# A change to a kernel

A Trainium2 kernel in raw Bass. Each change is traced through the code before it is run; then its result is given, and at the end why.

## The inputs

The reference program's inputs, by name, type and shape:

~~~text
x: float32 [4, 512, 512]
ctx_1024: float32 [4, 512, 256]
g_xattn: float32 [4]
g_ffn: float32 [4]
L0_xattn_in_proj_w: float32 [512, 256]
L0_xattn_conv_w: float32 [512, 1, 4]
L0_xattn_conv_b: float32 [512]
L0_xattn_x_proj_w: float32 [48, 512]
L0_xattn_dt_proj_w: float32 [512, 16]
L0_xattn_dt_proj_b: float32 [512]
L0_xattn_A_log: float32 [512, 16]
L0_xattn_D: float32 [512]
L0_ffn_w_gate: float32 [512, 2048]
L0_ffn_w_up: float32 [512, 2048]
L0_ffn_w_down: float32 [2048, 512]
L1_xattn_Wq: float32 [128, 256]
L1_xattn_bq: float32 [128]
L1_xattn_Wk: float32 [128, 256]
L1_xattn_bk: float32 [128]
L1_ffn_gate_w: float32 [1408, 512]
L1_ffn_up_w: float32 [1408, 512]
L1_ffn_down_w: float32 [512, 1408]
L1_ffn_gate_s: float32 [1408]
L1_ffn_up_s: float32 [1408]
L1_ffn_down_s: float32 [512]
L2_xattn_in_proj_w: float32 [512, 256]
L2_xattn_conv_w: float32 [512, 4]
L2_xattn_conv_b: float32 [512]
L2_xattn_x_proj_w: float32 [48, 512]
L2_xattn_dt_proj_w: float32 [512, 16]
L2_xattn_dt_proj_b: float32 [512]
L2_xattn_A_log: float32 [512, 16]
L2_xattn_D: float32 [512]
L2_ffn_gate_w: float32 [512, 1536]
L2_ffn_up_w: float32 [512, 1536]
L2_ffn_down_w: float32 [1536, 512]
L2_ffn_gate_scale: float32 [1536]
L2_ffn_up_scale: float32 [1536]
L2_ffn_down_scale: float32 [512]
L3_xattn_Wq: float32 [512, 2048]
L3_xattn_Wk: float32 [256, 2048]
L3_xattn_Wv: float32 [256, 2048]
L3_xattn_Wo: float32 [2048, 512]
L3_xattn_gq: float32 [128]
L3_xattn_gk: float32 [128]
L3_ffn_w1: float32 [2048, 512]
L3_ffn_b1: float32 [2048]
L3_ffn_gamma: float32 [2048]
L3_ffn_beta: float32 [2048]
L3_ffn_w2: float32 [512, 2048]
L3_ffn_b2: float32 [512]
~~~

## The kernel

This version passes the check below. Parts that the changes do not touch are left out, as marked.

~~~python
from contextlib import ExitStack
import numpy as np
import concourse.bass as bass
from concourse import mybir
P = 128
B, S, D = 4, 512, 512
CD = 256
NT = S // P
NK = D // P
CK = CD // P
EPS = 1e-5
F32 = mybir.dt.float32
BF16 = mybir.dt.bfloat16
I32 = mybir.dt.int32
ALU = mybir.AluOpType
ACT = mybir.ActivationFunctionType
AX = mybir.AxisListType
DI, DS, DC, DR = 512, 16, 4, 16
XP = DR + 2 * DS
NE = DI // P
NBC = 4
def mamba_tiles(last):
    names = []
    for n in range(DS):
# ... lines 25 to 42 stand in the diff
FIRST_TILES = {name: i for i, name in enumerate(
    [("in", 0, e) for e in range(NE)] + [("x", 0), ("c", 0), ("c", 1)] + [("dt", 0, e) for e in range(NE)])}
BATCH_TILES, LAST_TILES = mamba_tiles(False), mamba_tiles(True)
assert len(BATCH_TILES) % 4 == 0
GROUPS = {0: (4, 4, 4, 4), 1: (3, 3, 3, 2), 2: (3, 3, 3, 3)}
TILES = {s: sum(g) for s, g in GROUPS.items()}
TILE_COLS = 3 * D
SLOT = 4 * TILE_COLS
H, HD = 16, 128
HEAD_COLS = NK * HD + CK * 2 * HD
# ... lines 53 to 59 left out
def small_layout():
    at, n = {}, 0
    for m in (0, 1):
        for name, w in (("cw", NE * DC), ("cb", NE), ("dtb", NE), ("alog", NE * DS), ("dd", NE)):
# ... lines 64 to 77 left out
def flamingo(nc, x_d, ctx_d, small_d, rows_d, min_d, mdt_d, ffn_d, qk_d, head_d, wo_d, bit_d, out_d, stages=STAGES):
    with ExitStack() as stack:
# ... lines 80 to 95 left out
        mw = sb("mw", CK * DI + NE * XP + DI)
# ... lines 97 to 101 left out
        scratch = nc.dram_tensor("bc_scratch", (2 * B * 2 * DS, S), F32, kind="Internal").ap()
        ps = stack.enter_context(nc.psum_tensor("ps", [P, 8, 512], F32))
        def split(buf, *pieces):
            at, out = 0, []
            for n in pieces:
                out.append(buf[:, at:at + n])
                at += n
            assert at <= buf.shape[1], (at, buf.shape)
            return out
        def t3(ap, a):
            return ap.rearrange("p (a n) -> p a n", a=a)
# ... lines 113 to 122 left out
        def const(name):
            a, n = SMALL[name]
            return small[:, a:a + n]
        (m_h0, m_h1, m_delta, m_du, m_dA0, m_dA1, m_hT, m_zT, m_bcs, m_xd, m_cT, m_pad, m_diag) = split(
            arena[:, :], *[NE * S] * 8, NBC * S, S, NT * XP, NE * (S + DC - 1), NE * P)
        m_u, m_nd, m_e, m_w, m_u2, m_nd2 = split(ring, *[NE * S] * 6)
        m_next = ((m_u, m_nd), (m_u2, m_nd2))
        m_dA, m_h = (m_dA0, m_dA1), (m_h0, m_h1)
        m_bc = [m_bcs[:, i * S:(i + 1) * S] for i in range(NBC)]
        hT3, zT3, cT3 = t3(m_hT, NT), t3(m_zT, NT), t3(m_cT, NT)
# ... lines 133 to 162 left out
        def psb(bank, n=1):
            return ps[:, bank:bank + n, :].rearrange("p a n -> p (a n)").bitcast(BF16)
        small_loaded, rows_loaded, x_loaded = sem("small_loaded"), sem("rows_loaded"), sem("x_loaded")
        consts_ready, gates_ready, ident_ready = sem("consts_ready"), sem("gates_ready"), sem("ident_ready")
        x_done = sem("x_done")
# ... lines 168 to 170 left out
        ctx_loaded = sem("ctx_loaded")
        dve_chain, act_chain = sem("dve_chain"), sem("act_chain")
        mw_loaded = [sem("mw_loaded0"), sem("mw_loaded1")]
        tile_filled, tile_taken = sem("tile_filled"), sem("tile_taken")
# ... lines 175 to 177 left out
        sp_exp, sp_one, sp_corrected, sp_ln = sem("sp_exp"), sem("sp_one"), sem("sp_corrected"), sem("sp_ln")
        diag_ready = sem("diag_ready")
        zeros_added = sem("zeros_added")
        Du_ready, stash_ready, stash_stored, Du_summed = sem("Du_ready"), sem("stash_ready"), sem("stash_stored"), sem("Du_summed")
        delta_ready, dA_ready, scan_done, nsum_done = (
            sem("delta_ready"), sem("dA_ready"), sem("scan_done"), sem("nsum_done"))
# ... lines 184 to 225 left out
        STATES = DS // 2
# ... lines 227 to 234 left out
        def bc_row(m, b, i):
            return scratch[bass.ds(b * (2 * DS) + (m * (B * 2 * DS) + i), 1), :].partition_broadcast(P)
# ... lines 237 to 244 left out
        def batch_tiles(b, last):
            names = LAST_TILES if last else BATCH_TILES
            base = len(FIRST_TILES)
            def tile(*name):
                i = names[name]
                return b * len(BATCH_TILES) + (base + i), 4 + (base + i) % 4
            return tile
        def first_tiles(*name):
            i = FIRST_TILES[name]
            return i, 4 + i % 4
        class Chain:
# ... lines 256 to 269 left out
            def batches_peeled(self, n, n_last, body):
                self.start += self.k
                def counted(b, last):
                    self.it, self.n, self.k = b, n, 0
                    body(b, last)
                    assert self.k == (n_last if last else n), ("links of the body", last, self.k)
                batches(self.eng, counted)
                self.start, self.k, self.it = self.start + (B - 1) * n + n_last, 0, 0
        block = stack.enter_context(nc.Block())
        @block.sync
        def _(sp):
# ... lines 281 to 283 left out
            for m in range(2):
                sp.dma_start(mws[m][:, 0:MW], min_d[m * P:(m + 1) * P, :]).then_inc(mw_loaded[m], 16)
                sp.dma_start(wdt[m], mdt_d[m * DR:(m + 1) * DR, :]).then_inc(mw_loaded[m], 16)
            sp.dma_start(down_rows[:, :], rows_d[:, 8:8 + 2 * D].partition_broadcast(P)).then_inc(rows_loaded, 16)
            for b in range(B):
                sp.dma_start(t3(xres[:, b * NT * D:(b + 1) * NT * D], NT),
                             x_d[b * S:(b + 1) * S, :].rearrange("(t p) d -> p t d", p=P)).then_inc(x_loaded, 16)
# ... lines 291 to 293 left out
            def mamba(stage):
                def store_bc(m, b, xd):
                    rows = scratch[bass.ds(b * (2 * DS) + m * (B * 2 * DS), 2 * DS), :]
                    sp.wait_ge(tile_taken, xd + 1)
                    sp.dma_start(rows, m_xd[DR:XP, :]).then_inc(bc_stored[m], 16)
                store_bc(0, 0, first_tiles("x", 0)[0])
                def body(b, last):
                    tile = batch_tiles(b, last)
                    for n in range(DS):
                        row = bc_row(0, b, n)
                        if n == 0:
# ... lines 305 to 321 stand in the diff
                sp.wait_ge(x_done, B * stage)
                for b in range(B):
                    if b >= 2:
                        sp.wait_ge(g_y_ready, b - 1)
                        sp.wait_ge(g_tr, (b - 1) * NT)
                    if b == 0:
                        sp.wait_ge(s_y_stored, 2 * B * 16)
                    sp.dma_start(g_y[b % 2], stashed(2, b)).then_inc(g_loaded[b % 2], 16)
            def ffn(stage, s):
                def body(b):
                    at = 0
                    for g, n in enumerate(GROUPS[s]):
                        if g >= 2:
                            sp.wait_ge(up_done, b * TILES[s] + (TILE_BASE[s] + sum(GROUPS[s][:g - 1])))
                        elif not isinstance(b, int):
                            sp.wait_ge(up_done, b * TILES[s] + (TILE_BASE[s] - sum(GROUPS[s][g + 3:])))
                        elif s:
# ... lines 339 to 348 left out
                    if s == 1:
                        if not isinstance(b, int):
# ... lines 351 to 360 left out
            def attention1(stage):
                sp.wait_ge(x_done, B * stage)
                sp.dma_start(a_w, qk_d).then_inc(a_wloaded, 16)
                load_ctx(0, x_done, B * stage)
                with sp.Fori(1, B) as b:
                    load_ctx(b, a_qk, b * 2)
            def attention3(stage):
                sp.wait_ge(x_done, B * stage)
# ... lines 369 to 383 left out
            def bitnet(stage):
                sp.wait_ge(h_out_ready, B * H)
                for buf, name, arrived in ((b_b1, "b1", b_b1_loaded), (b_gamma, "gamma", b_rloaded),
                                           (b_beta, "beta", b_rloaded), (b_b2, "b2", b_rloaded)):
                    at, n = ROWS[name]
                    sp.dma_start(buf, rows_d[:, at:at + n].partition_broadcast(P)).then_inc(arrived, 16)
# ... lines 390 to 393 left out
            for b in range(B):
                if stages == 8:
                    sp.wait_ge(b_done, NT * (b + 1))
                else:
                    sp.wait_ge(x_done, B * (stages - 1) + b + 1)
# ... lines 399 to 402 left out
        def _(pool):
# ... lines 404 to 416 left out
            def feed_states(stage, s):
                pool.wait_ge(x_done, B * stage)
                if s == 0:
                    pool.wait_ge(stash_stored, B * 48)
# ... lines 421 to 424 left out
                def body(b, last):
# ... lines 426 to 432 left out
                    for j in range(STATES):
# ... lines 434 to 437 left out
                        pool.dma_start(s_C, bc_row(1, b, DS + n)).then_inc(s_C_loaded, 16)
# ... lines 439 to 448 left out
        def _(act):
            chain = Chain(act, act_chain)
            act.wait_ge(small_loaded, 32)
            nc.scalar.activation(gates[:, 8:16], gates[:, 0:8], ACT.Tanh).then_inc(gates_ready, 1)
            for m in range(2):
                nc.scalar.activation(const(("alog", m)), const(("alog", m)), ACT.Exp).then_inc(gates_ready, 1)
            act.wait_ge(consts_ready, 1)
            def take_lnT(stage, b):
                for k in range(NK):
                    act.wait_ge(tr_done, (b + B * LNT[stage]) * NK + (k + 1))
                    last = nc.scalar.activation(lnT3[:, k, :], ps[:, 4 + k, :], ACT.Copy)
                last.then_inc(lnT_ready, 1)
            def state_decay(s, b, j):
# ... lines 462 to 465 left out
                for e in range(NE):
                    last = nc.scalar.activation(t3(s_dA, NE)[:, e, 1:], t3(s_delta, NE)[:, e, 1:], ACT.Exp,
                                                scale=t3(const(("alog", 1)), NE)[:, e, n:n + 1])
                last.then_inc(s_dA_ready, 1)
            def mamba(stage):
                alog = t3(const(("alog", 0)), NE)
                delta3, e3 = t3(m_delta, NE), t3(m_e, NE)
                def take_inproj(m, f, tile):
                    if not (isinstance(f, int) and f == 0):
                        act.wait_ge(conv_done, f)
                    for e in range(NE):
                        i, bank = tile("in", m, e)
                        act.wait_ge(tile_filled, i + 1)
                        nc.scalar.activation(pad3[:, e, DC - 1:], ps[:, bank, :], ACT.Copy).then_inc(tile_taken, 1)
                def silu_u(f, m):
                    u3, cb = t3(m_next[m][0], NE), const(("cb", m))
                    act.wait_ge(conv_done, f + 1)
                    for e in range(NE):
                        last_u = nc.scalar.activation(u3[:, e, :], u3[:, e, :], ACT.Silu, bias=cb[:, e:e + 1])
                    last_u.then_inc(u_ready, 1)
                def take_xd(f, m, b, tile):
                    i, bank = tile("x", m)
                    act.wait_ge(tile_filled, i + 1)
                    if m:
                        act.wait_ge(bc_stored[0], b * 16 + 16)
                    elif not (isinstance(f, int) and f == 0):
                        act.wait_ge(bc_stored[1], b * 16)
                    nc.scalar.activation(m_xd[0:XP, :], ps[0:XP, bank, :], ACT.Copy).then_inc(tile_taken, 1)
                def take_c(tile):
                    for half in range(2):
                        i, bank = tile("c", half)
# ... lines 497 to 511 stand in the diff
                    nc.scalar.activation(m_w, m_w, ACT.Ln).then_inc(sp_ln, 1)
                def decay(n):
                    for e in range(NE):
                        last_a = nc.scalar.activation(t3(m_dA[n % 2], NE)[:, e, 1:], delta3[:, e, 1:], ACT.Exp,
                                                      scale=alog[:, e, n:n + 1])
                    last_a.then_inc(dA_ready, 1)
# ... lines 518 to 576 stand in the diff
                    if b >= 2:
                        act.wait_ge(g_y_ready, b - 1)
                    act.wait_ge(ln_ready, B * stage + b + 1)
                    nc.scalar.activation(g_z[b % 2], ln[:, :], ACT.Silu).then_inc(g_z_ready, 1)
            def ffn(stage, s):
                T = TILES[s]
                act.wait_ge(x_done, B * stage)
                take_lnT(stage, 0)
                def body(b, last):
                    state_decay(s, b, 0)
                    for t in range(T):
# ... lines 588 to 592 left out
                        scale = const(("gs", s))[:, t:t + 1] if s else 1.0
                        nc.scalar.activation(f_sg[t % 2], ps[:, 4 + 2 * (t % 2), :], ACT.Silu, scale=scale
# ... lines 595 to 602 left out
            def ffn8(stage):
                T, base = TILES[2], TILE_BASE[2]
                act.wait_ge(x_done, B * stage)
                take_lnT(stage, 0)
                def body(b, last):
                    for t in range(T):
                        act.wait_ge(gate_done, b * T + (base + t + 1))
                        act.wait_ge(h_ready, b * T + (base + max(t - 1, 0)))
                        nc.scalar.activation(e_sg[t % 2], ps[:, 4 + 2 * (t % 2), :], ACT.Silu,
                                             scale=const(("gs", 2))[:, t:t + 1]).then_inc(sg_ready, 1)
# ... lines 613 to 616 left out
            def attention1(stage):
                act.wait_ge(x_done, B * stage)
                P3, PT3 = t3(a_P, NT), t3(a_PT, NT)
                neg, total = stat[:, 64:68], stat[:, 68:72]
                def body(b, last):
                    act.wait_ge(x_done, b + B * stage)
                    take_lnT(stage, b)
                    act.wait_ge(a_qk, 2 * b + 1)
                    nc.scalar.activation(a_q, ps[:, 0, :], ACT.Identity, bias=const("bq")).then_inc(a_qk_ready, 1)
                    act.wait_ge(a_qk, 2 * b + 2)
                    nc.scalar.activation(a_k, ps[:, 1, :], ACT.Identity, bias=const("bk")).then_inc(a_qk_ready, 1)
# ... lines 628 to 632 left out
                    for k in range(NT):
                        act.wait_ge(a_tr, b * NT + (k + 1))
                        last_t = nc.scalar.activation(PT3[:, k, :], ps[:, k, :], ACT.Copy)
                    last_t.then_inc(a_PT_ready, 1)
                batches(act, body)
            def attention3(stage):
                P3, PT3 = t3(h_P, NT), t3(h_PT, NT)
                rs, nb, total, gqk = stat[:, 100:104], stat[:, 104:108], stat[:, 108:112], stat[:, 112:113]
                def take_kv(b, h):
# ... lines 642 to 644 left out
                    nc.scalar.activation(h_kv[h % 2], ps[:, 0:2, :], ACT.Copy).then_inc(h_kv_raw, 1)
                def take_q(b, h):
                    act.wait_ge(h_qp, b * H + (h + 1))
                    nc.scalar.activation(h_q, ps[:, 3, :], ACT.Copy)
                    nc.scalar.activation(h_sq, ps[:, 3, :], ACT.Square).then_inc(h_q_ready, 1)
                def take_kT(b, h):
                    act.wait_ge(h_ktr, b * H + (h + 1))
                    nc.scalar.activation(h_kT[h % 2], ps[:, 2, :], ACT.Copy, scale=gqk).then_inc(h_kT_ready, 1)
# ... lines 653 to 658 left out
                def body(b, last):
                    for h in range(H):
                        for t in range(NT):
                            act.wait_ge(h_max, (b * H + h) * NT + (t + 1))
                            nc.scalar.activation(P3[:, t, :], ps[:, 4 + t, :], ACT.Exp, bias=nb[:, t:t + 1],
                                                 scale=rs[:, t:t + 1], accum_out=total[:, t:t + 1]).then_inc(h_exp, 1)
# ... lines 665 to 667 left out
                        for k in range(NT):
                            act.wait_ge(h_tr, (b * H + h) * NT + (k + 1))
                            nc.scalar.activation(PT3[:, k, :], ps[:, 4 + k, :], ACT.Copy).then_inc(h_PT_ready, 1)
# ... lines 671 to 673 left out
                        nc.scalar.activation(h_out3[:, h, :], ps[:, 0, :], ACT.Copy).then_inc(h_out_ready, 1)
                    if not last:
                        start(b + 1)
                act.wait_ge(x_done, B * stage)
                start(0)
                batches(act, body)
            def bitnet(stage):
                dq1, sc2, rnd = stat[:, 116:120], stat[:, 132:134], stat[:, 134:135]
                def take_xqT(u):
                    act.wait_ge(b_xtr, u + 1)
                    act.wait_ge(b_mm1, u)
                    nc.scalar.activation(b_xqT, psb(4)[:, 0:D], ACT.Copy).then_inc(b_xT_ready, 1)
                def take_hqT(u):
                    act.wait_ge(b_htr, u + 1)
                    act.wait_ge(b_mm2, u)
                    nc.scalar.activation(b_hqT, psb(5, 2), ACT.Copy).then_inc(b_hT_ready, 1)
                def scale_up(u, j):
                    act.wait_ge(b_scale_ready, u + 1)
                    nc.scalar.activation(b_ga[j % 2], b_ga[j % 2], ACT.Identity, scale=sc2[:, j % 2:j % 2 + 1], bias=rnd
                                         ).then_inc(b_round, 1)
                def step(batch, j, first=False, left=B * NT):
                    u = batch * NT + j
                    if left > 1:
# ... lines 697 to 700 left out
                        nc.scalar.activation(b_ga[jn % 2], ps[:, 0:4, :], ACT.Gelu, scale=dq1[:, jn:jn + 1]
# ... lines 702 to 707 left out
                act.wait_ge(x_done, B * stage)
# ... lines 709 to 711 left out
                nc.scalar.activation(b_ga[0], ps[:, 0:4, :], ACT.Gelu, scale=dq1[:, 0:1]).then_inc(b_gelu, 1)
# ... lines 713 to 719 left out
        def _(pe):
# ... lines 721 to 731 left out
            def mamba(stage):
                u3, diag3 = t3(m_u, NE), t3(m_diag, NE)
                def free(i):
                    if not (isinstance(i, int) and i < 4):
                        pe.wait_ge(tile_taken, i - 3)
                def inproj(m, ctx_count, tile):
                    pe.wait_ge(ctx_loaded, ctx_count * 16)
                    for e in range(NE):
                        i, bank = tile("in", m, e)
                        free(i)
                        product(ps[:, bank, :], [(win[m][:, c, e * P:(e + 1) * P], ctx3[:, c, :]) for c in range(CK)]
                                ).then_inc(tile_filled, 1)
                def xproj(f, m, tile):
                    w3 = t3(m_next[m][0], NE)
                    i, bank = tile("x", m)
                    free(i)
                    pe.wait_ge(u_ready, f + 1)
                    product(ps[0:XP, bank, :], [(wxp[m][:, e, :], w3[:, e, :]) for e in range(NE)]).then_inc(tile_filled, 1)
                def turn_c(tile):
                    for half in range(2):
                        i, bank = tile("c", half)
                        for j in range(2):
                            t = 2 * half + j
# ... lines 755 to 763 stand in the diff
                def body(b, last):
                    tile = batch_tiles(b, last)
                    for n in range(DS):
                        h3 = t3(m_h[n % 2], NE)
                        pe.wait_ge(scan_done, b * DS + (n + 1))
                        for t in range(NT):
                            i, bank = tile("h", n, t)
                            free(i)
                            for e in range(NE):
                                mm = nc.tensor.transpose(ps[:, bank, e * P:(e + 1) * P], h3[:, e, t * P:(t + 1) * P], ident[:, :])
                            mm.then_inc(tile_filled, 1)
                        if n == 0:
                            pe.wait_ge(y_ready, b)
                        for t in range(NT):
                            pe.wait_ge(tile_taken, tile("h", n, t)[0] + 1)
                            mm = nc.tensor.matmul(ps[:, t, :], ident[:, :], hT3[:, t, :], start=(n == 0), stop=(n == DS - 1))
                        mm.then_inc(nsum_done, 1)
                        if n == 0:
                            for t in range(NT):
                                for e in range(NE):
                                    mm = nc.tensor.matmul(ps[:, t, e * P:(e + 1) * P], u3[:, e, t * P:(t + 1) * P],
                                                          diag3[:, e, :], start=False, stop=False)
# ... lines 786 to 798 stand in the diff
                                free(i)
# ... lines 800 to 819 stand in the diff
                for b in range(B):
                    y3 = t3(g_y[b % 2], NE)
                    pe.wait_ge(g_y_ready, b + 1)
                    if b < 2:
                        pe.wait_ge(x_done, B * stage)
                    else:
                        pe.wait_ge(x_done, B * stage + b - 1)
                    for t in range(NT):
                        for e in range(NE):
                            mm = nc.tensor.transpose(ps[:, 4 * (b % 2) + t, e * P:(e + 1) * P], y3[:, e, t * P:(t + 1) * P], ident[:, :])
                        mm.then_inc(g_tr, 1)
            def ffn(stage, s):
                T = TILES[s]
                pe.wait_ge(x_done, B * stage)
                transpose_ln(stage, 0)
                def body(b, last):
# ... lines 836 to 852 left out
                    def down(g):
# ... lines 854 to 861 left out
                        if g == 0:
                            pe.wait_ge(x_done, b + B * stage)
# ... lines 864 to 882 left out
            def ffn8(stage):
# ... lines 884 to 886 left out
                pe.wait_ge(x_done, B * stage)
                transpose_ln(stage, 0)
                def body(b, first, last):
# ... lines 890 to 901 left out
                    def down(g):
# ... lines 903 to 905 left out
                        if g == 0:
                            pe.wait_ge(x_done, b + B * stage)
# ... lines 908 to 931 left out
            def attention1(stage):
# ... lines 933 to 935 left out
                def body(b, last):
                    pe.wait_ge(x_done, b + B * stage)
# ... lines 938 to 956 left out
            def attention3(stage):
                P3, PT3 = t3(h_P, NT), t3(h_PT, NT)
                pe.wait_ge(h_wo_loaded, 16)
                def body(b, last):
# ... lines 961 to 997 left out
                    if isinstance(b, str):
# ... lines 999 to 1002 left out
                    for h in range(H):
                        pe.wait_ge(h_kT_ready, b * H + (h + 1))
                        if h == 0:
                            pe.wait_ge(x_done, b + B * stage)
# ... lines 1007 to 1036 left out
                pe.wait_ge(x_done, B * stage)
# ... lines 1038 to 1042 left out
            def bitnet(stage):
# ... lines 1044 to 1076 left out
                pe.wait_ge(x_done, B * stage)
# ... lines 1078 to 1093 left out
        def _(dve):
            v = nc.vector
            chain = Chain(dve, dve_chain)
            link = chain.link
            dve.wait_ge(gates_ready, 3)
            for m in range(2):
                v.tensor_scalar(const(("alog", m)), const(("alog", m)), -1.0, None, ALU.mult)
            v.memset(stat[:, 134:135], RND)
            gqk = v.tensor_tensor(stat[:, 112:113], const("gq"), const("gk"), ALU.mult)
            gqk.then_inc(consts_ready, 1)
            dve.wait_ge(ident_ready, 5)
            def rsqrt(out, a, n, tmp):
                half, sq = tmp[:, 0:n], tmp[:, n:2 * n]
                v.tensor_scalar(half, a, -0.5, None, ALU.mult)
                link(v.tensor_scalar(out.bitcast(I32), a.bitcast(I32), 1, None, ALU.logical_shift_right))
                link(v.tensor_scalar(out.bitcast(I32), out.bitcast(I32), -1.0, float(0x5F3759DF), ALU.mult, ALU.add))
                for _ in range(3):
                    link(v.tensor_tensor(sq, out, out, ALU.mult))
                    link(v.tensor_tensor(sq, sq, half, ALU.mult))
                    link(v.scalar_tensor_tensor(out=out, in0=sq, scalar=1.5, in1=out, op0=ALU.add, op1=ALU.mult))
            def layernorm(stage, b):
                st, mv, var, rs, tmp = stat[:, 0:24], stat[:, 24:32], stat[:, 32:36], stat[:, 36:40], stat[:, 40:48]
                for t in range(NT):
                    last = v.bn_stats(st[:, 6 * t:6 * t + 6], x_tile(b, t))
                link(last)
                v.memset(stat[:, 159:160], 0.0)
                for t in range(NT):
                    last = v.bn_aggr(mv[:, 2 * t:2 * t + 2], st[:, 6 * t:6 * t + 6])
                link(last)
                link(v.tensor_scalar(var, mv.rearrange("p (t c) -> p t c", c=2)[:, :, 1], EPS, None, ALU.add))
                rsqrt(rs, var, NT, tmp)
                if stage in LNT:
# ... lines 1126 to 1131 stand in the diff
                last.then_inc(ln_ready, 1)
            LN_LINKS = 3 + 11
            def add_x(stage, b, t, product):
                return v.scalar_tensor_tensor(out=x_tile(b, t), in0=product, scalar=tg(stage), in1=x_tile(b, t),
                                              op0=ALU.mult, op1=ALU.add)
            def state_step(s, b, i):
                j, k = divmod(i, 4)
                h3, y3 = t3(s_h, NE), t3(s_y, NE)
                Bn, Cn = (v_.unsqueeze(1).broadcast_to([P, NE, S]) for v_ in (s_B, s_C))
# ... lines 1141 to 1147 left out
                elif k == 1:
# ... lines 1149 to 1151 left out
                elif k == 2:
# ... lines 1153 to 1160 left out
            def mamba(stage):
                def convolve(f, m, tile):
                    cw, conv3 = t3(const(("cw", m)), NE), t3(m_next[m][0], NE)
                    for j in range(DC - 1, -1, -1):
                        for e in range(NE):
                            if j == DC - 1:
                                dve.wait_ge(tile_taken, tile("in", m, e)[0] + 1)
                                ins = v.tensor_scalar(conv3[:, e, :], pad3[:, e, j:j + S], cw[:, e, j:j + 1], None, ALU.mult)
                            else:
                                ins = v.scalar_tensor_tensor(out=conv3[:, e, :], in0=pad3[:, e, j:j + S],
                                                             scalar=cw[:, e, j:j + 1], in1=conv3[:, e, :],
                                                             op0=ALU.mult, op1=ALU.add)
                        if j:
                            link(ins)
                    ins.then_inc(conv_done, 1)
                def softplus(f, m):
                    nd = m_next[m][1]
                    dve.wait_ge(sp_exp, f + 1)
                    link(v.tensor_scalar(m_w, m_e, 1.0, None, ALU.add))
                    v.scalar_tensor_tensor(out=m_e, in0=m_w, scalar=1.0, in1=m_e, op0=ALU.subtract, op1=ALU.subtract
                                           ).then_inc(sp_one, 1)
                    dve.wait_ge(sp_one, f + 1)
                    v.tensor_tensor(nd, nd, m_e, ALU.subtract).then_inc(sp_corrected, 1)
                def take_next(f, b):
                    dve.wait_ge(sp_ln, f + 1)
                    dve.wait_ge(sp_corrected, f + 1)
                    v.tensor_tensor(m_delta, m_nd, m_w, ALU.add).then_inc(delta_ready, 1)
                def body(b, last):
                    front_b, front_a = 2 * b + 1, 2 * b + 2
                    tile = batch_tiles(b, last)
                    for n in range(DS):
                        Bn = m_bc[n % NBC].unsqueeze(1).broadcast_to([P, NE, S])
                        h = m_h[n % 2]
                        dve.wait_ge(bc_loaded[n % NBC], b * (DS // NBC * 16) + (n // NBC + 1) * 16)
                        if n >= 2:
                            dve.wait_ge(tile_filled, tile("h", n - 2, NT - 1)[0] + 1)
                        link(v.tensor_tensor(t3(h, NE), t3(m_du, NE), Bn, ALU.mult))
# ... lines 1198 to 1224 stand in the diff
                    dve.wait_ge(y_ready, b + 1)
                    x = xres[:, bass.ds(b * (NT * D), NT * D)]
                    v.scalar_tensor_tensor(out=x, in0=m_zT, scalar=tg(stage), in1=x, op0=ALU.mult, op1=ALU.add
                                           ).then_inc(x_done, 1)
                for i in range(2):
                    v.memset(t3(m_dA[i], NE)[:, :, 0:1], 0.0)
                link(v.memset(pad3[:, :, 0:DC - 1], 0.0))
# ... lines 1232 to 1245 stand in the diff
                    if b < B - 1:
                        layernorm(stage, b + 1)
                    dve.wait_ge(g_loaded[b % 2], (b // 2 + 1) * 16)
                    dve.wait_ge(g_z_ready, b + 1)
                    v.tensor_tensor(g_y[b % 2], g_y[b % 2], g_z[b % 2], ALU.mult).then_inc(g_y_ready, 1)
                    for t in range(NT):
                        dve.wait_ge(g_tr, b * NT + t + 1)
                        ins = add_x(stage, b, t, ps[:, 4 * (b % 2) + t, :])
                    ins.then_inc(x_done, 1)
# ... lines 1255 to 1282 left out
            def ffn(stage, s):
                T = TILES[s]
                dve.wait_ge(x_done, B * stage)
# ... lines 1286 to 1289 left out
                layernorm(stage, 0)
                def body(b, last):
                    t = 0
                    for g, n in enumerate(GROUPS[s]):
# ... lines 1294 to 1301 left out
                        for j in range(n):
# ... lines 1303 to 1307 left out
                            else:
                                ins = v.scalar_tensor_tensor(out=hT[:, j, :], in0=up, scalar=const(("us", s))[:, t:t + 1],
# ... lines 1310 to 1317 left out
                        if g == 1 and not last:
                            layernorm(stage, b + 1)
# ... lines 1320 to 1331 left out
                    ins.then_inc(x_done, 1)
                return body
            def run_ffn(stage, s):
                body = ffn(stage, s)
                n = {0: 4 * 4, 1: NT}[s]
                chain.batches_peeled(n + LN_LINKS, n, body)
                dve.wait_ge(x_done, B * (stage + 1))
            def ffn8(stage):
# ... lines 1340 to 1352 left out
                def body(b, first, last):
                    for g in range(4):
                        for j in range(n):
# ... lines 1356 to 1360 left out
                            v.scalar_tensor_tensor(out=h3[:, j, :], in0=ps[:, 5 + 2 * (t % 2), :],
                                                   scalar=const(("us", 2))[:, t:t + 1], in1=e_sg[t % 2],
# ... lines 1363 to 1371 left out
                        if g == 1 and not last:
                            layernorm(stage, b + 1)
# ... lines 1374 to 1381 left out
                    ins.then_inc(x_done, 1)
                dve.wait_ge(x_done, B * stage)
                layernorm(stage, 0)
# ... lines 1385 to 1390 left out
                links = 4 * 3 + LN_LINKS + 3 + 2 * NT - 1
                chain.start, chain.k = chain.start + chain.k, 0
                with dve.Fori(1, B - 1) as b:
                    chain.start, chain.it, chain.n = chain.start - links, b, links
                    body(b, False, False)
                    assert chain.k == links, chain.k
                chain.start, chain.k, chain.it = chain.start + (B - 1) * links, 0, 0
                body(B - 1, False, True)
                dve.wait_ge(x_done, B * (stage + 1))
            def attention1(stage):
                P3 = t3(a_P, NT)
                neg, total, inv = stat[:, 64:68], stat[:, 68:72], stat[:, 72:76]
                def body(b, last):
                    dve.wait_ge(x_done, b + B * stage)
                    layernorm(stage, b)
# ... lines 1406 to 1415 left out
                    ins.then_inc(x_done, 1)
                chain.batches(LN_LINKS + 1, body)
# ... lines 1418 to 1425 left out
            def bit_front(c):
# ... lines 1427 to 1442 left out
                if not (isinstance(c, int) and c == 0):
# ... lines 1444 to 1453 left out
            def attention3(stage):
# ... lines 1455 to 1491 left out
                def body(b, last):
# ... lines 1493 to 1505 left out
                    if not last:
                        layernorm(stage, b + 1)
                        norm_keys(b + 1, 0)
                        query_scales(b + 1, 0)
                    elif stages > 7:
# ... lines 1511 to 1515 left out
                    ins.then_inc(x_done, 1)
                dve.wait_ge(x_done, B * stage)
                bit_scales()
                layernorm(stage, 0)
# ... lines 1520 to 1523 left out
                chain.batches_peeled(n + LN_LINKS + KEYS, n + (FRONT if stages > 7 else 0), body)
            def bitnet(stage):
# ... lines 1526 to 1565 left out
                dve.wait_ge(x_done, B * stage)
# ... lines 1567 to 1570 left out
                with dve.Fori(1, B - 1) as c:
                    chain.it, chain.n, start = c, n, chain.k
                    chain.start -= n
                    for j in range(NT):
                        step(c, j)
                    assert chain.k == start + n, chain.k - start
                chain.start, chain.k, chain.it = chain.start + n + start + (B - 2) * n, 0, 0
# ... lines 1578 to 1642 left out
~~~

## The check

Each version is built for the chip and then run in the instruction-level simulator with its race detector on. The run must end, and the outputs must be finite and agree with the reference within bounds. A version can fail by a data race, a semaphore race, a deadlock, NaN or inf, wrong values, a read of memory that it has not written, or a refusal by the build. The simulator fills memory that was never written with NaN and refuses most reads of bytes that still belong to an earlier tile.

## Change 1, to the kernel above

~~~diff
--- before.py
+++ after.py
@@ -25,18 +25,18 @@
         names += [("h", n, t) for t in range(4)]
         if n == 0:
             names += [("in", 1, e) for e in range(NE)]
-        if n == 4:
+        if n == 2 and not last:
+            names += [("in", 0, e) for e in range(NE)]
+        if n == 3:
             names += [("x", 1)]
-        if n == 5:
-            names += [("dt", 1, e) for e in range(NE)]
+        if n in (4, 5):
+            names += [("dt", 1, 2 * (n - 4) + e) for e in range(2)]
         if n == 8 and not last:
-            names += [("in", 0, e) for e in range(NE)]
-        if n == 11:
+            names += [("x", 0)]
+        if n in (9, 10) and not last:
+            names += [("dt", 0, 2 * (n - 9) + e) for e in range(2)]
+        if n == 14:
             names += [("z", t) for t in range(4)]
-        if n == 12 and not last:
-            names += [("x", 0)]
-        if n == 13 and not last:
-            names += [("dt", 0, e) for e in range(NE)]
         if n == 15 and not last:
             names += [("c", 0), ("c", 1)]
     return {name: i for i, name in enumerate(names)}
@@ -305,17 +305,17 @@
                             sp.wait_ge(bc_stored[0], b * 16 + 16)
                         sp.wait_ge(scan_done, b * DS + max(n - (NBC - 1), 0))
                         sp.dma_start(m_bc[n % NBC], row).then_inc(bc_loaded[n % NBC], 16)
-                        if n == 5 and not last:
+                        if n == 2 and not last:
                             load_ctx(b + 1, tile_filled, tile("in", 1, NE - 1)[0] + 1)
                         if n == 7:
                             store_bc(1, b, tile("x", 1)[0])
-                        if n == 11:
+                        if n == 12 and not last:
+                            store_bc(0, b + 1, tile("x", 0)[0])
+                        if n == 13:
                             places = [stashed(a, b) for a in range(3)]
                             sp.wait_ge(stash_ready, b + 1)
-                            for place, buf in zip(places, (m_nd2, m_u2, m_e)):
+                            for place, buf in zip(places, (m_nd2, m_u2, m_zT)):
                                 sp.dma_start(place, buf).then_inc(stash_stored, 16)
-                        if n == 15 and not last:
-                            store_bc(0, b + 1, tile("x", 0)[0])
                 batches(sp, body)
                 sp.wait_ge(stash_stored, B * 48)
             def gate_mamba(stage):
@@ -497,15 +497,17 @@
                         act.wait_ge(tile_filled, i + 1)
                         nc.scalar.activation(m_cT[:, half * 2 * XP:(half + 1) * 2 * XP], ps[:, bank, 0:2 * XP], ACT.Copy
                                              ).then_inc(tile_taken, 1)
-                def exp_abs(m, tile):
+                def take_dt(m, half, tile):
                     nd3, dtb = t3(m_next[m][1], NE), const(("dtb", m))
-                    for e in range(NE):
+                    for e in (2 * half, 2 * half + 1):
                         i, bank = tile("dt", m, e)
                         act.wait_ge(tile_filled, i + 1)
                         nc.scalar.activation(e3[:, e, :], ps[:, bank, :], ACT.Abs, bias=dtb[:, e:e + 1])
                         nc.scalar.activation(nd3[:, e, :], ps[:, bank, :], ACT.Relu, bias=dtb[:, e:e + 1]
                                              ).then_inc(tile_taken, 1)
-                    act.wait_ge(tile_taken, i + 1)
+                def exp_abs(m, tile):
+                    take_dt(m, 1, tile)
+                    act.wait_ge(tile_taken, tile("dt", m, NE - 1)[0] + 1)
                     nc.scalar.activation(m_e, m_e, ACT.Exp, scale=-1.0).then_inc(sp_exp, 1)
                 def ln_w(f):
                     act.wait_ge(sp_one, f + 1)
@@ -518,59 +520,70 @@
                 def body(b, last):
                     front_b, front_a = 2 * b + 1, 2 * b + 2
                     tile = batch_tiles(b, last)
-                    act.wait_ge(delta_ready, b + 1)
-                    decay(0)
-                    decay(1)
                     for n in range(DS):
+                        act.wait_ge(scan_done, b * DS + (n + 1))
+                        if n + 2 < DS:
+                            decay(n + 2)
+                        elif not last:
+                            if n + 2 == DS:
+                                act.wait_ge(delta_ready, b + 2)
+                            decay(n + 2 - DS)
+                        if n == 1:
+                            take_inproj(1, front_b, tile)
+                        if n == 3:
+                            silu_u(front_b, 1)
+                            if not last:
+                                take_inproj(0, front_a, tile)
+                        if n == 4:
+                            take_xd(front_b, 1, b, tile)
+                        if n == 5:
+                            take_dt(1, 0, tile)
+                        if n == 6:
+                            exp_abs(1, tile)
+                        if n == 7:
+                            act.wait_ge(x_done, b + B * stage)
+                            for e in range(NE):
+                                last_d = nc.scalar.activation(zT3[:, e, :], t3(m_u2, NE)[:, e, :], ACT.Copy,
+                                                              scale=const(("dd", 1))[:, e:e + 1])
+                            last_d.then_inc(Du_ready, 1)
+                        if n == 8 and not last:
+                            silu_u(front_a, 0)
+                        if n == 9:
+                            if not last:
+                                take_xd(front_a, 0, b + 1, tile)
+                            ln_w(front_b)
+                        if n == 10 and not last:
+                            act.wait_ge(sp_corrected, front_b + 1)
+                            take_dt(0, 0, tile)
+                        if n == 11 and not last:
+                            exp_abs(0, tile)
+                        if n == 13 and not last:
+                            ln_w(front_a)
+                        if n == 15:
+                            act.wait_ge(stash_stored, b * 48 + 48)
+                            for t in range(NT):
+                                i, bank = tile("z", t)
+                                act.wait_ge(tile_filled, i + 1)
+                                nc.scalar.activation(zT3[:, t, :], ps[:, bank, :], ACT.Silu).then_inc(tile_taken, 1)
                         for t in range(NT):
                             i, bank = tile("h", n, t)
                             act.wait_ge(tile_filled, i + 1)
                             nc.scalar.activation(hT3[:, t, :], ps[:, bank, :], ACT.Copy,
                                                  scale=cT3[:, t, DR + DS + n:DR + DS + n + 1]).then_inc(tile_taken, 1)
-                        if n + 2 < DS:
-                            act.wait_ge(scan_done, b * DS + (n + 1))
-                            decay(n + 2)
-                        if n == 0:
-                            take_inproj(1, front_b, tile)
-                        if n == 3:
-                            silu_u(front_b, 1)
-                        if n == 4:
-                            take_xd(front_b, 1, b, tile)
-                        if n == 5:
-                            exp_abs(1, tile)
-                        if n == 7:
-                            ln_w(front_b)
-                            act.wait_ge(sp_corrected, front_b + 1)
-                            for e in range(NE):
-                                last_d = nc.scalar.activation(e3[:, e, :], t3(m_u2, NE)[:, e, :], ACT.Copy,
-                                                              scale=const(("dd", 1))[:, e:e + 1])
-                            last_d.then_inc(Du_ready, 1)
-                        if n == 8 and not last:
-                            take_inproj(0, front_a, tile)
-                        if n == 11:
-                            if not last:
-                                silu_u(front_a, 0)
-                            for t in range(NT):
-                                i, bank = tile("z", t)
-                                act.wait_ge(tile_filled, i + 1)
-                                nc.scalar.activation(zT3[:, t, :], ps[:, bank, :], ACT.Silu).then_inc(tile_taken, 1)
-                        if not last:
-                            if n == 12:
-                                take_xd(front_a, 0, b + 1, tile)
-                            if n == 13:
-                                act.wait_ge(stash_stored, b * 48 + 48)
-                                exp_abs(0, tile)
-                            if n == 15:
-                                take_c(tile)
-                                ln_w(front_a)
-                                act.wait_ge(tile_taken, tile("c", 1)[0] + 1)
+                    if not last:
+                        take_c(tile)
+                        act.wait_ge(tile_taken, tile("c", 1)[0] + 1)
                 take_inproj(0, 0, first_tiles)
                 silu_u(0, 0)
                 take_xd(0, 0, 0, first_tiles)
                 take_c(first_tiles)
+                take_dt(0, 0, first_tiles)
                 exp_abs(0, first_tiles)
                 ln_w(0)
                 act.wait_ge(tile_taken, first_tiles("c", 1)[0] + 1)
+                act.wait_ge(delta_ready, 1)
+                decay(0)
+                decay(1)
                 batches(act, body)
             def gate_mamba(stage):
                 for b in range(B):
@@ -755,9 +768,9 @@
                             mm = nc.tensor.transpose(ps[:, bank, j * XP:(j + 1) * XP], m_xd[0:XP, t * P:(t + 1) * P],
                                                      ident[0:XP, 0:XP])
                         mm.then_inc(tile_filled, 1)
-                def dt(m, tile):
+                def dt(m, half, tile):
                     pe.wait_ge(tile_taken, tile("x", m)[0] + 1)
-                    for e in range(NE):
+                    for e in (2 * half, 2 * half + 1):
                         i, bank = tile("dt", m, e)
                         free(i)
                         product(ps[:, bank, :], [(wdt[m][:, e * P:(e + 1) * P], m_xd[0:DR, :])]).then_inc(tile_filled, 1)
@@ -786,13 +799,17 @@
                             mm.then_inc(Du_summed, 1)
                             pe.wait_ge(mw_loaded[1], 32)
                             inproj(1, b + 1, tile)
-                        if n == 4:
+                        if n == 2 and not last:
+                            inproj(0, b + 2, tile)
+                        if n == 3:
                             xproj(2 * b + 1, 1, tile)
-                        if n == 5:
-                            dt(1, tile)
+                        if n in (4, 5):
+                            dt(1, n - 4, tile)
                         if n == 8 and not last:
-                            inproj(0, b + 2, tile)
-                        if n == 11:
+                            xproj(2 * b + 2, 0, tile)
+                        if n in (9, 10) and not last:
+                            dt(0, n - 9, tile)
+                        if n == 14:
                             pe.wait_ge(ln_ready, b + (B * stage + 1))
                             for k in range(NT):
                                 i, bank = tile("z", k)
@@ -800,20 +817,15 @@
                                 for t in range(NT):
                                     mm = nc.tensor.transpose(ps[:, bank, t * P:(t + 1) * P], ln3[:, t, k * P:(k + 1) * P], ident[:, :])
                                 mm.then_inc(tile_filled, 1)
-                        if not last:
-                            if n == 12:
-                                xproj(2 * b + 2, 0, tile)
-                            if n == 13:
-                                dt(0, tile)
-                            if n == 15:
-                                turn_c(tile)
-                pe.wait_ge(mw_loaded[0], 32)
+                        if n == 15 and not last:
+                            turn_c(tile)
                 inproj(0, 1, first_tiles)
                 xproj(0, 0, first_tiles)
                 pe.wait_ge(tile_taken, first_tiles("c", 1)[0] - 3)
                 pe.wait_ge(tile_taken, first_tiles("x", 0)[0] + 1)
                 turn_c(first_tiles)
-                dt(0, first_tiles)
+                dt(0, 0, first_tiles)
+                dt(0, 1, first_tiles)
                 pe.wait_ge(diag_ready, 1)
                 batches(pe, body)
             def gate_mamba(stage):
@@ -1126,6 +1138,8 @@
                     dve.wait_ge(tr_done, (b + B * LNT[stage]) * NK)
                 elif stage:
                     dve.wait_ge(g_z_ready, b)
+                elif not (isinstance(b, int) and b == 0):
+                    dve.wait_ge(tile_filled, batch_tiles(b - 1, False)("z", NT - 1)[0] + 1)
                 for t in range(NT):
                     last = v.tensor_scalar(ln3[:, t, :], x_tile(b, t), mv[:, 2 * t:2 * t + 1], rs[:, t:t + 1],
                                            ALU.subtract, ALU.mult)
@@ -1198,27 +1212,29 @@
                         dve.wait_ge(dA_ready, b * DS + (n + 1))
                         v.tensor_tensor_scan(h, m_dA[n % 2], h, 0.0, ALU.mult, ALU.add).then_inc(scan_done, 1)
                         if n == 2:
+                            dve.wait_ge(stash_stored, b * 48)
                             convolve(front_b, 1, tile)
-                        if n == 6:
+                        if n == 5 and not last:
+                            dve.wait_ge(Du_summed, b + 1)
+                            convolve(front_a, 0, tile)
+                        if n == 7:
                             softplus(front_b, 1)
-                        if n == 7:
-                            dve.wait_ge(x_loaded, 16 * B)
-                            layernorm(stage, b)
-                        if n == 8:
+                        if n == 10:
                             dve.wait_ge(sp_ln, front_b + 1)
                             dve.wait_ge(sp_corrected, front_b + 1)
                             link(v.tensor_tensor(m_nd2, m_nd2, m_w, ALU.add))
                             dve.wait_ge(Du_ready, b + 1)
                             v.tensor_tensor(m_u2, m_nd2, m_u2, ALU.mult).then_inc(stash_ready, 1)
-                        if n == 10 and not last:
-                            dve.wait_ge(Du_summed, b + 1)
-                            convolve(front_a, 0, tile)
+                        if n == 12 and not last:
+                            softplus(front_a, 0)
                         if n == 14 and not last:
-                            softplus(front_a, 0)
+                            dve.wait_ge(scan_done, b * DS + (n + 1))
+                            dve.wait_ge(dA_ready, b * DS + DS)
+                            take_next(front_a, b + 1)
                     if not last:
-                        take_next(front_a, b + 1)
                         dve.wait_ge(delta_ready, b + 2)
                         link(v.tensor_tensor(m_du, m_delta, m_u, ALU.mult))
+                        layernorm(stage, b + 1)
                     dve.wait_ge(nsum_done, b * DS + DS)
                     dve.wait_ge(tile_taken, tile("z", NT - 1)[0] + 1)
                     v.tensor_tensor(m_zT, ps[:, 0:4, :].rearrange("p a n -> p (a n)"), m_zT, ALU.mult).then_inc(y_ready, 1)
@@ -1232,14 +1248,16 @@
                 for e in range(NE):
                     ins = v.tensor_scalar(t3(m_diag, NE)[:, e, :], ident[:, :], const(("dd", 0))[:, e:e + 1], None, ALU.mult)
                 ins.then_inc(diag_ready, 1)
+                dve.wait_ge(x_loaded, 16 * B)
+                layernorm(stage, 0)
                 convolve(0, 0, first_tiles)
                 softplus(0, 0)
                 take_next(0, 0)
                 dve.wait_ge(delta_ready, 1)
                 link(v.tensor_tensor(m_du, m_delta, m_u, ALU.mult))
                 front = 3 + 1
-                n = DS + front + 1 + LN_LINKS
-                chain.batches_peeled(n + front + 1, n, body)
+                n = DS + front + 1
+                chain.batches_peeled(n + front + 1 + LN_LINKS, n, body)
             def gate_mamba(stage):
                 layernorm(stage, 0)
                 for b in range(B):
~~~

### Trace

1. The diff, in order.
 - Tile names: `in 0`, `x`, `dt` (now in halves) and `z` move to other n. This touches the tile numbering and PSUM banks 4 to 7.
 - SP: `load_ctx` moves from n 5 to 2, `store_bc(0)` from 15 to 12, the stash from 11 to 13, with `m_zT` in place of `m_e`.
 - ACT: `take_dt` is split out. The body now waits on `scan_done` first, decays run across batches, and the Du product goes to zT3.
 - PE: `dt` is in halves and the extras move. `pe.wait_ge(mw_loaded[0], 32)` goes away before the first `inproj`.
 - DVE: `layernorm` gets a wait on the z tiles. Convolve, softplus, stash, take_next and layernorm move, and the link counts change.

2. Tile count. A batch holds 64 h + 4 in1 + 4 in0 + 1 x1 + 4 dt1 + 1 x0 + 4 dt0 + 4 z + 2 c = 88, divisible by 4, so the assertion holds. `FIRST_TILES` has 4+3+4 = 11. PE fills h(n), then the extras of n. ACT takes the extras of n-1 at the top of n: in1 at 1, in0 at 3, x1 at 4, dt1 at 5 and 6, x0 at 9, dt0 at 10 and 11, z at 15, c after the loop. The take order equals the fill order, and `free(i)` asks for i-3 taken (`turn_c` has no `free`, but stands behind PE's own waits on `tile_taken`), so each bank is emptied before it is refilled.

3. Links. The last body has DS = 16 for h, 3 for convolve(1), 1 for softplus(1) and 1 for the stash, total 21, which is `DS + front + 1`. Other bodies add 3+1 for front_a, 1 for m_du and `LN_LINKS`, which is `front + 1 + LN_LINKS`. The builder's assertion is met.

4. Is there a cycle around n = 2 and 3? PE at n=2 runs `inproj(0, b+2)`, which needs `ctx_loaded` of b+2. SP gives it at n=2 after `tile_filled` for the last in1 tile, filled by PE at n=0. SP's row loads before that need `scan_done` at b*16 and, at n=0, `bc_stored[0]` at b*16+16, from a store issued before this body. ACT at n=3 takes in0 after `silu_u(front_b, 1)`, which needs convolve 1. That convolve runs on DVE at n=2 after tiles taken by ACT at n=1. PE's h(3,0) needs in0 tile 0 taken, an ACT action that does not need h(3). No cycle. The context buffer is overwritten only after the in1 products have completed.

5. Can pad be overwritten early? `take_inproj(0, front_a)` waits `conv_done >= 2b+2`, the count after convolve(1) of batch b. Closed. Convolve(0) at n=5 writes m_u after `Du_summed >= b+1`, so PE's diagonal products have read it; m_du for this batch was computed from m_u by the same in-order DVE, before later linked work.

6. zT as a temporary. ACT writes zT3 at n=7 after `x_done >= b + B*stage`, so the previous batch's DVE read of m_zT is over. `last_d.then_inc(Du_ready)` precedes DVE's wait on `Du_ready`, which precedes `stash_ready`, and SP stores after that. The z take at n=15 waits `stash_stored >= b*48+48`, all three DMAs in full. m_u2 is next rewritten by convolve(1) at n=2 after `stash_stored >= b*48`. Closed.

7. m_xd. x0 is written by ACT at n=9 after `bc_stored[1] >= (b+1)*16`, issued by SP at n=7. PE's dt1 reads of m_xd finished before ACT took the dt1 tiles at 5 and 6. `store_bc(0, b+1)` at n=12 waits for the x0 take. The next x1 overwrite waits `bc_stored[0]`, and PE's turn_c reads are behind the taken c tiles. Closed.

8. m_e, m_w, m_delta. `take_dt(0, 0)` at n=10 follows `sp_corrected >= front_b+1`, so m_e is free. DVE's m_w use for the stash at n=10 precedes its softplus at n=12. ACT's `ln_w(front_a)` at 13 follows `sp_one`. DVE's `take_next` at n=14 waits `dA_ready >= b*16+16`; decay(15) is issued by ACT at n=13 on `scan_done` b*16+14, which DVE has already posted. ACT at n=14 then waits `delta_ready >= b+2`. No cycle, and m_delta is read before it is overwritten. Decay 0 of the next batch overwrites dA0 after `scan_done` b*16+15, the last dA0 scan.

9. Layernorm. ln(0) is made in the prologue after `x_loaded`. ln(b+1) is made after `tile_filled` passes batch b's last z tile, filled at n=14. PE's z waits `ln_ready >= b+1`. For b=1 that count comes from the end of DVE's body 0. Closed.

10. The SP loop at n=13 waits for the stash from DVE n=10. This needs rows up to 10, already issued, and Du from ACT n=7. Rows 14 and 15 follow. No cycle.

11. The PE prologue is now
 `inproj(0, 1, first_tiles)`
with `pe.wait_ge(mw_loaded[0], 32)` removed. `inproj` reads `win[m][:, c, e * P:(e + 1) * P]` with m=0. The bytes are written by `sp.dma_start(mws[m][:, 0:MW], ...).then_inc(mw_loaded[m], 16)`, and wdt[0] by the second DMA on the same semaphore. What orders them with the first matmul? Only `pe.wait_ge(ctx_loaded, ctx_count * 16)` = 16 stands in `inproj`, and `free(i)` is skipped for i < 4. ctx_loaded belongs to another DMA. The Trainium skill page on DMA states that two DMAs are not ordered even on one queue, and that the ordering available is the DMA's own completion semaphore. So ctx_loaded at 16 says nothing about mws[0].

12. Can another semaphore carry it? In the mamba code printed, the only remaining weight wait is `pe.wait_ge(mw_loaded[1], 32)` at n=0 of the body, for the other half and after the prologue. `u_ready` and `tile_taken` derive from these very matmuls, so they cannot order them after the load. Lines 721 to 731, PE's opening, are left out; a wait there on mw_loaded[0] would have made the removed one redundant, and nothing printed shows it.

13. Weighing. The schedule moves in steps 2 to 10 close. The fault is the removed wait: the DMA write of mws[0] and PE's first LDWEIGHTS/matmul reads have no ordering on any schedule, in the very first PE work of the stage. If the load happens to land first, values are right, yet the race detector still sees unordered accesses. NaN from unwritten bytes would need the load to be late, though it was issued before the others. The forecast is a data race on the mamba weights buffer between SP's DMA and TensorE.

Verdict before the run: it fails with a data race (chance of passing: 6 in 100).

### Result

The version failed with a data race.

~~~text
RaceCondition: Single-core race (core 0)
READ(mw) without proper synchronization with prior op WRITE(mw) that updates mw_loaded0 to 16, but this READ only waited on mw_loaded0 >= 0. The prior op is SDMA packets on HWDGE queue of SP (qSPDynamicHW) engines 0,1,2,3,4,5,6,7,8,9,10,11,12,13,14,15 (#3 on engine 0).
Prior Instruction I-55 :  SP DMACopy out=[dt.float32@mw_set:[[1728, 128], [1, 1216]]] in=[dt.float32@in_mamba_in_set:[[1216, 128], [1, 1216]]] queue=qSPDynamicHW mode=Copy oob_is_err=True cce_op=AluOpType.bypass single_packet=False ant_dge_precooked=True  update:S[mw_loaded0]+=16
Current Instruction I-4257 :  PE Matmult wait:S[ctx_loaded]>=16 out=[dt.float32@ps_set+2048:[[4096, 128], [1, 512]]] in=[dt.float32@ctx_set:[[1024, 128], [1, 512]], dt.float32@mw_set:[[1728, 128], [1, 128]]] start_tensor_calc=True stop_tensor_calc=False tile_size=(128, 128) tile_position=(0, 0) 
~~~

## Trying a fix

Step 11 found it: the `READ(mw)` of PE's I-4257 waited on `mw_loaded0 >= 0` and on `ctx_loaded >= 16` only, against I-55's `WRITE(mw)`. The repair must supply the full 32 of both `mw_loaded[0]` loads ahead of the first `inproj`, which also covers `wxp[0]` and `wdt[0]`.

~~~diff
--- before.py
+++ after.py
@@ -820,4 +820,5 @@
                         if n == 15 and not last:
                             turn_c(tile)
+                pe.wait_ge(mw_loaded[0], 32)
                 inproj(0, 1, first_tiles)
                 xproj(0, 0, first_tiles)
~~~

Both DMAs that raise `mw_loaded[0]` give 32, so every PE read of the first weight set follows them; they wait on no PE work in the printed lines, so no deadlock arises. `mw_loaded[1]` keeps its own wait. No link or tile number changes. The remaining risk is a second fault in the moved schedule, hidden so far because the race stopped the run at the first product; steps 2 to 10 found its orders closed. Chance of passing: 87 in 100.

The patched version passed the check.

The run confirms that the restored wait cures the race and that no second fault shows in the simulator; the patched version was not run on a chip. It keeps the whole moved schedule, and only this deleted line returns. It gives up one overlap: the first `inproj` reads `win[0]` alone, yet also waits for `wdt[0]`. The body's `pe.wait_ge(mw_loaded[1], 32)` still stands, so the other half needs no mending.

## Why change 1 failed

The deciding rule is in the Trainium skill's DMA page: the full increment of a DMA's own semaphore shows that its data has landed, an intermediate value does not, and two DMAs are not ordered even on one queue. With two loads on one semaphore, 16 could be a mixture of both, so the full count of both is needed. Before the change, the deleted wait at that full count protected these reads. A chip has no such ordering either, and PE could read stale weights; how often is not run.

The trace in hindsight. Steps 11 and 12 decided it. The counts of step 2 (88 and 11) and step 3 (21) recount correctly. Step 13 says that the load "was issued before the others", which is unsupported: the message calls it #3 on engine 0, and the opening lines of the SP block are left out. Step 12 rested on the left-out opening of the PE block; the message's `mw_loaded0 >= 0` settles that no wait for it stood there.

To carry over. When a change deletes a wait for a load, look for another wait on that load's own full semaphore count ahead of the first read, on the reading engine or on an engine that the reader then waits for. A wait on a DMA that was issued before that load does not replace it.
